# A change to a kernel

A Trainium2 kernel in raw Bass. Each change is traced through the code before it is run; then its result is given, and at the end why.

## The inputs

From the reference program:

~~~python
kernel_name = 'mk_prb_d4_jaxref_r8_2ae51d'
~~~

The reference program's inputs, by name, type and shape:

~~~text
L0_attn_x: float32 [16, 256, 128]
L0_attn_log_A: float32 [128, 64]
L0_attn_B_param: float32 [128, 64]
L0_attn_C_param: float32 [128, 64]
L0_attn_D_param: float32 [128]
L0_attn_log_dt: float32 [128]
L0_attn_ln_gamma: float32 [128]
L0_attn_ln_beta: float32 [128]
L0_attn_W_out: float32 [128, 128]
L0_attn_b_out: float32 [128]
L0_ffn_ln_scale: float32 [128]
L0_ffn_ln_bias: float32 [128]
L0_ffn_gate_w: float32 [8, 128]
L0_ffn_Wg: float32 [8, 128, 256]
L0_ffn_Wu: float32 [8, 128, 256]
L0_ffn_Wd: float32 [8, 256, 128]
L0_ffn_sWg: float32 [128, 256]
L0_ffn_sWu: float32 [128, 256]
L0_ffn_sWd: float32 [256, 128]
L1_attn_Wq: float32 [128, 128]
L1_attn_Wk: float32 [128, 128]
L1_attn_Wv: float32 [128, 128]
L1_attn_Wo: float32 [128, 128]
L1_attn_bo: float32 [128]
L1_ffn_w_gate: int32 [384, 128]
L1_ffn_w_up: int32 [384, 128]
L1_ffn_w_down: int32 [128, 384]
L2_attn_Wq: float32 [128, 128]
L2_attn_bq: float32 [128]
L2_attn_Wk: float32 [128, 128]
L2_attn_bk: float32 [128]
L2_attn_Wv: float32 [128, 128]
L2_attn_bv: float32 [128]
L2_attn_Wo: float32 [128, 128]
L2_attn_bo: float32 [128]
L2_ffn_w1_w: float32 [512, 128]
L2_ffn_w1_s: float32 [512]
L2_ffn_w2_w: float32 [512, 128]
L2_ffn_w2_s: float32 [512]
L2_ffn_h1_w: float32 [512, 512]
L2_ffn_h1_s: float32 [512]
L2_ffn_h2_w: float32 [512, 512]
L2_ffn_h2_s: float32 [512]
L2_ffn_w3_w: float32 [128, 512]
L2_ffn_w3_s: float32 [128]
L3_attn_Wq: float32 [128, 128]
L3_attn_Wk: float32 [128, 128]
L3_attn_Wv: float32 [128, 128]
L3_attn_Wo: float32 [128, 128]
L3_ffn_cn_w1: float32 [128, 128]
L3_ffn_cn_b1: float32 [128]
L3_ffn_cn_w2: float32 [128, 64]
L3_ffn_cn_b2: float32 [64]
L3_ffn_cn_w3: float32 [64, 32]
L3_ffn_cn_b3: float32 [32]
L3_ffn_cn_w4: float32 [32, 1]
L3_ffn_cn_b4: float32 [1]
L3_ffn_gc_w1: float32 [128, 64]
L3_ffn_gc_b1: float32 [64]
L3_ffn_gc_w2: float32 [64, 32]
L3_ffn_gc_b2: float32 [32]
L3_ffn_gc_w3: float32 [32, 1]
L3_ffn_gc_b3: float32 [1]
L3_ffn_adaptive_range: float32 [1]
~~~

## The kernel

This version passes the check below. Parts that the changes do not touch are left out, as marked.

~~~python
from collections import namedtuple
from contextlib import ExitStack
import concourse.bass as bass
from concourse import mybir
F32 = mybir.dt.float32
F16 = mybir.dt.float16
I32 = mybir.dt.int32
ALU = mybir.AluOpType
ACT = mybir.ActivationFunctionType
AX = mybir.AxisListType
P = 128
BATCH, SEQ, DM = 16, 256, 128
TILES = BATCH * SEQ // P
CHUNK = 512
NCH = BATCH * SEQ // CHUNK
TPC = CHUNK // P
NST = 64
NE = 8
INTER = 256
IT = INTER // P
HEADS, HD = 16, 8
# ... lines 22 to 26 left out
def sl(i, n):
    return bass.ds(i, n)
def spread(ap, dims):
    return bass.AP(tensor=ap.tensor, offset=ap.offset, ap=[list(ap.ap[0])] + dims)
class Program:
    def __init__(self, nc, ctx, dram, out):
        self.nc, self.ctx, self.dram, self.out = nc, ctx, dram, out
        self.stage_sems = ExitStack()
        self.used = []
    def sem(self, name):
        s = self.stage_sems.enter_context(self.nc.semaphore(name))
# ... lines 38 to 48 left out
    def sb(self, name, shape, dt=F32, ctx=None):
        return (ctx or self.ctx).enter_context(self.nc.sbuf_tensor(name, shape, dt))
KPAD = SEQ + P
# ... lines 52 to 59 stand in the diff
ROW, SENT = DM + 16, DM + 2
HT = TILES // 2
HALF_QUADS = -(-((TOKENS + NE * (P - 1)) // P) // TPC)
QUADS, HALF_BLOCKS = 2 * HALF_QUADS, HALF_QUADS * TPC
BLOCKS = QUADS * TPC
BLANKS = 6
QUARTERS = 4
TW = 4
NO_ROW = 2.0 * TOKENS
XR, YR = 4, 8
# ... lines 70 to 73 left out
def set_stacked_rows(sp, k, tag, keys, done):
    rows = k.dram["stack_rows"][keys].unsqueeze(1).to_broadcast([P, BATCH, SEQ])
    sp.dma_start(k.stacked[tag][keys][:, 3], rows).then_inc(done, 16)
def layer0(k, ctx):
    nc, d = k.nc, k.dram
    sb = lambda name, shape, dt=F32: k.sb(name, shape, dt, ctx=ctx)
    shared = sb("gate_up_then_rows", [P, 2 * (NE + 1) * INTER])
# ... lines 81 to 84 left out
    w_out, gate = sb("w_W_out", [P, DM]), sb("w_gate", [P, NE])
# ... lines 86 to 90 left out
    xh, xl = sb("ex_x_hi", [P, BATCH * SEQ], F16), sb("ex_x_lo", [P, BATCH * SEQ], F16)
    lags_i, lags = sb("lags_i", [P, 2, KD], I32), sb("lags", [P, 2, KD])
    order_i, order = sb("order_i", [P, NE], I32), sb("order", [P, NE])
    marks_i, marks = sb("marks_i", [P, HT + TILES + BLOCKS], I32), sb("marks", [P, HT + BLOCKS])
    filled_levels, block_of = marks[:, 0:HT], marks[:, HT:HT + BLOCKS]
    before, ones16 = sb("tokens_ahead", [P, P], F16), sb("ones16", [P, P], F16)
    ones, anti = sb("ones", [P, P]), sb("anti_triangle", [P, P])
    dt, ea, nr, cb = sb("ssm_dt", [P, 1]), sb("ssm_ea", [P, NST]), sb("ssm_nr", [P, NST]), sb("ssm_cb", [P, NST])
# ... lines 99 to 110 stand in the diff
    red, inv, top = sb("gate_red", [P, TILES]), sb("gate_inv", [P, TILES]), sb("gate_top", [P, 2, TILES])
    chosen = sb("gate_chosen", [P, TILES * NE], F16)
    weight = sb("gate_weight", [P, 2, TILES])
# ... lines 114 to 130 stand in the diff
    ids, row_weight = sb("rows_back_to", [P, YR, TPC], U32), sb("rows_weight", [P, YR, TPC])
    xqh, xql = (xh[:, m * 2 * CHUNK:(m + 1) * 2 * CHUNK].rearrange("p (m t) -> p m t", m=2) for m in range(2))
    ysc = [slots[:, m] for slots in (xl[:].bitcast(F32).rearrange("p (m b c) -> p m b c", m=YR // 2, c=DM),
                                     powers_then_toeplitz[:].rearrange("p (m b c) -> p m b c", m=YR // 2, c=DM))
           for m in range(YR // 2)]
    st, mv, std, rstd = k.st, k.mv, k.std, k.rstd
    rows_in = nc.dram_tensor("expert_rows", (BLOCKS * P, ROW), F32).ap()
    rows_out = nc.dram_tensor("expert_outs", (2 * TOKENS, DM), F32).ap()
# ... lines 139 to 146 left out
    ea_done, step = k.sem("ssm_pre"), k.sem("ssm_step")
# ... lines 148 to 150 left out
    prepared, logits_done = k.sem("gate_prepared"), k.sem("gate_logits")
    raw_mm, raw_copied = k.sem("gate_raw"), [k.sem(f"gate_raw_copied{m}") for m in range(2)]
# ... lines 153 to 159 stand in the diff
    t_in = [k.sem(f"conv_toeplitz{m}") for m in range(TW)]
    rows_back, folded = k.sem("kernel_rows_back"), k.sem("W_out_folded")
    sums_mm, sums_copied, bias_mm, bias_ready = k.sem("kernel_sums"), k.sem("kernel_sums_copied"), k.sem("beta_out"), k.sem("beta_out_ready")
    c_mm, y_copied, y_stored = k.sem("conv_mm"), k.sem("conv_y"), [k.sem(f"conv_stored{m}") for m in range(2)]
    yc_in, o_mm, o_added = [k.sem(f"out_in{m}") for m in range(2)], k.sem("out_mm"), k.sem("out_added")
    gate_mm, up_mm, sg_ready, h_ready = k.sem("ex_gate"), k.sem("ex_up"), k.sem("ex_silu"), k.sem("ex_h")
    down_mm, acc_done = k.sem("ex_down"), k.sem("ex_acc")
    xg_in, q_turned = [k.sem(f"rows_in{m}") for m in range(XR)], k.sem("rows_turned")
    q_hi, q_lo, ids_done = k.sem("rows_hi_done"), k.sem("rows_lo_done"), k.sem("rows_ids")
    out_copied, send_turn = k.sem("expert_out_copied"), k.sem("send_turn")
    out_sent = [k.ctx.enter_context(nc.semaphore(f"expert_out_sent{m}")) for m in range(YR)]
    yg_in, sum_mm = [k.sem(f"outs_in{c}") for c in range(NCH)], k.sem("outs_summed")
    GB, UB, OB, CB = (0, 1), (2, 3), (4, 5), (6, 7)
    LOGITS, RANKS, RATES, KB, RAW, ROWS_B = 4, 5, 3, (7, 6), (6, 7), 6
    PARTS = (slice(NE * INTER, N_EX * INTER), slice(0, NE * INTER))
    lg = k.ps[:, LOGITS, 0:TILES * NE].rearrange("p (t e) -> p t e", e=NE)
    lg_parts = k.ps[:, LOGITS, 0:TILES * NE].rearrange("p (g c t e) -> p g c t e", g=2, c=4, e=NE)
# ... lines 177 to 184 stand in the diff
        return z[:, t, 0:DM]
    def chunk(c):
        return sl(c * CHUNK, CHUNK)
    with nc.Block() as block:
        @block.sync
        def _(sp):
# ... lines 191 to 193 left out
            def everywhere(dst, src, sem):
                sp.dma_start(dst[:], bass.AP(tensor=src.tensor, offset=src.offset, ap=[[0, P], [1, DM]])).then_inc(sem, 16)
# ... lines 196 to 222 left out
            sp.dma_start(w_out[:], d["W_outT"]).then_inc(wout_in, 16)
            sp.wait_ge(ids_set, 3)
            sp.dma_start(rows_in.rearrange("(p n) w -> p (n w)", p=P).rearrange("p (m w) -> p m w", m=BLANKS),
                         no_row.unsqueeze(1).to_broadcast([P, BLANKS, BLANK])).then_inc(rows_blank, 16)
            sp.wait_ge(zero_set, 1)
            sp.dma_start(k.kpad[:, SEQ:KPAD], zero[:]).then_inc(k_stored, 16)
            sp.wait_ge(k_copied, 2)
            for j in range(4):
# ... lines 231 to 246 stand in the diff
                    sp.wait_ge(q_turned, q - XR + 1)
# ... lines 248 to 282 stand in the diff
            arrived, late = k.late[1]
            for q in range(QUADS):
                if q + XR == HALF_QUADS:
                    wait_rows(1)
                if q + XR < QUADS:
                    load_rows(q + XR)
# ... lines 289 to 305 left out
        def _(pool):
# ... lines 307 to 318 left out
            pool.iota(marks_i[:, 0:HT], pattern=[[P, HT]], base=0, channel_multiplier=0).then_inc(ids_set, 1)
            pool.iota(marks_i[:, HT:HT + BLOCKS], pattern=[[1, BLOCKS]], base=0,
                      channel_multiplier=0).then_inc(ids_set, 1)
            pool.memset(no_row, NO_ROW).then_inc(ids_set, 1)
            pool.iota(marks_i[:, HT + BLOCKS:], pattern=[[P, TILES]], base=0, channel_multiplier=1).then_inc(ids_set, 1)
            pool.wait_ge(ids_set, 4)
            pool.tensor_copy(marks[:], marks_i[:, 0:HT + BLOCKS]).then_inc(ids_set, 1)
            pool.tensor_copy(z[:, :, DM], marks_i[:, HT + BLOCKS:]).then_inc(ids_set, 1)
            pool.memset(zero[:], 0.0).then_inc(zero_set, 1)
            pool.memset(z[:, :, SENT:], 0.0).then_inc(ids_set, 1)
# ... lines 329 to 335 stand in the diff
            pool.memset(ones[:], 1.0)
            pool.memset(anti[:], 1.0).then_inc(const, 1)
# ... lines 338 to 347 left out
            QT2 = TILES // QUARTERS
            def send_rows(half, group):
                n, first_tile = group * TPC // HT, half * HT + group * TPC % HT
# ... lines 351 to 365 stand in the diff
                pool.wait_ge(out_copied, q + 3)
                pool.sem_inc(send_turn, 1)
                for b in range(TPC):
                    pool.indirect_dma_start(rows_out, bass.IndirectOffsetOnAxis(ap=ids[:, r, b:b + 1], axis=0),
                                            ysc[r][:, b, :], None, bounds_check=2 * TOKENS - 1,
                                            oob_is_err=False).then_inc(out_sent[r], 16)
            GROUPS = 2 * HT // TPC
            for group in range(GROUPS):
                send_rows(0, group)
            for group in range(5):
                send_rows(1, group)
# ... lines 377 to 381 left out
        def _(act):
            act.sem_inc(y_copied, 2)
            act.sem_inc(out_copied, 2)
            act.sem_inc(sg_ready, 2)
            def copy_turned(c):
                act.wait_ge(turned, 4 * c + 4)
                act.activation(k.xT[:, c * CHUNK:(c + 1) * CHUNK], k.ps[:, OB[c % 2], :], ACT.Copy).then_inc(xT_ready, 1)
            def high_parts(m):
                act.wait_ge(gu_in[m], 32)
                for n in "gu":
                    act.activation(w_hi[n][:, PARTS[m]], wg[n][:, PARTS[m]], ACT.Copy).then_inc(w_hi_done, 1)
# ... lines 393 to 396 left out
            for q in range(XQ):
# ... lines 398 to 403 left out
                if q == 2:
                    act.wait_ge(rate_mm, 1)
                    act.activation(rate_T[:], rates, ACT.Copy).then_inc(rate_copied, 1)
# ... lines 407 to 410 left out
            act.activation(raw[:, 0, :], k.ps[:, RAW[0], :], ACT.Copy).then_inc(raw_copied[0], 1)
# ... lines 412 to 416 left out
            for c in range(NCH):
                at = slice(c * CHUNK, (c + 1) * CHUNK)
                act.activation(xh[:, at], k.xT[:, at], ACT.Copy).then_inc(hi_done, 1)
            act.wait_ge(chain, 4)
            act.activation(pr[:], pr[:], ACT.Exp).then_inc(exped, 1)
            def second_norm(tiles):
                for t in tiles:
                    act.activation(u[t % 2][:, t // 2, :], zt(t), ACT.Copy, scale=s2[:, t:t + 1]).then_inc(u_ready, 1)
# ... lines 425 to 432 left out
            for half in range(2):
                act.activation(kn[:, half, :], k.ps[:, KB[half], 0:SEQ], ACT.Copy).then_inc(k_copied, 1)
            def copy_y(step):
# ... lines 436 to 446 stand in the diff
            second_norm(range(TILES // 2, TILES))
            act.wait_ge(slots_ready, 2)
            for c in range(4):
# ... lines 450 to 452 left out
                copy_y(of_two(c))
            with act.Fori(0, NCH // 2 - 2) as i:
# ... lines 455 to 463 stand in the diff
                if not isinstance(a, int) or a * 4 + r:
                    act.wait_ge(up_mm, a * 8 + (NCH + r - 1) * IT)
                act.activation(xqh[:, r % 2], k.ps[:, ROWS_B, :], ACT.Copy).then_inc(q_hi, 1)
            def copy_out(q):
# ... lines 468 to 471 left out
                for b in range(TPC):
                    ins = act.activation(ysc[r][:, b, :], k.ps[:, OB[q % 2], b * P:b * P + P], ACT.Copy,
# ... lines 474 to 484 left out
            for c in range(NCH):
                act.wait_ge(stats_done, TILES + c * TPC + TPC)
                act.activation(k.x[:, c * TPC:c * TPC + TPC, :], k.ps[:, c, :].rearrange("p (t c) -> p t c", c=P),
                               ACT.Copy).then_inc(x_copied, 1)
        @block.tensor
        def _(pe):
            pe.sem_inc(down_mm, 2)
            def rate_turns():
                pe.wait_ge(step, 2)
# ... lines 494 to 498 left out
            def logits(c):
                pe.wait_ge(xT_ready, c + 1)
                rows = slice(32 * (c % 4), 32 * (c % 4) + NE)
# ... lines 502 to 504 left out
            def turn_logits():
                for m in range(2):
                    pe.wait_ge(raw_copied[m], 1)
                    for t in range(TPC):
                        pe.matmul(lg_parts[:, m, :, t, :], raw[:, m, t * P:t * P + P], pick_rows, start=True, stop=True,
                                  skip_group_check=True)
                pe.matmul(lb, bias[:], gate[:], start=True, stop=True, skip_group_check=True).then_inc(logits_done, 1)
# ... lines 512 to 526 left out
            def kernel_sums():
# ... lines 528 to 537 left out
                for half in range(2):
                    for j in range(4):
                        o = k.ps[32 * j:32 * j + KD, KB[half], 0:SEQ].rearrange("p (c b) -> p c b", b=KD)[:, :, KD - 1]
                        row = (half * 4 + j) * KD
                        ins = pe.matmul(o, at_zero[:], d_row[:, row:row + KD], start=False, stop=True,
                                        skip_group_check=True)
                ins.then_inc(k_mm, 1)
            def ranks():
# ... lines 546 to 549 left out
                pe.matmul(totals, ones16[:], chosen[:], start=True, stop=True, skip_group_check=True).then_inc(rank_mm, 1)
# ... lines 551 to 557 left out
            def gate_up(c):
                pe.wait_ge(hi_done, c + 1)
                pe.wait_ge(lo_done, c + 1)
                for it in range(IT):
                    pe.wait_ge(sg_ready, c * IT + it + 1)
                    product(GB[it], "g", it, c).then_inc(gate_mm, 1)
                    pe.wait_ge(h_ready, c * IT + it + 1)
                    product(UB[it], "u", it, c).then_inc(up_mm, 1)
            def down(m, made, own=None):
                pe.wait_ge(h_ready, made + 2)
                for t in range(TPC):
                    for it in range(IT):
                        at = NE * INTER + it * DM if own is None else own[t * IT + it]
                        ins = pe.matmul(k.ps[:, OB[m], t * P:t * P + P], h[:, m, it, t * P:t * P + P],
                                        wd[:, sl(at, DM)], start=(it == 0), stop=(it == IT - 1), skip_group_check=True)
                ins.then_inc(down_mm, 1)
            def shared_down(c, m):
                pe.wait_ge(acc_done, c + 1)
                down(m, c * IT + IT)
# ... lines 577 to 591 stand in the diff
                pe.wait_ge(rows_back, 16)
                pe.wait_ge(y_copied, STEPS + 2)
                for n in range(2):
                    ins = pe.matmul(k.ps[:, CB[1], n * DM:n * DM + DM], kernel_rows[:, n * P:n * P + P], w_beta[:],
                                    start=True, stop=True)
                ins.then_inc(sums_mm, 1)
            def beta_out():
                pe.wait_ge(sums_copied, 1)
                pe.matmul(k.ps[:, CB[1], 0:DM], anti[:], sums[:, DM:2 * DM], start=True, stop=True)
                pe.matmul(k.ps[:, CB[1], DM:2 * DM], anti[:], sums[:, 0:DM], start=True, stop=False)
# ... lines 602 to 613 stand in the diff
            kernel_sums()
            ranks()
# ... lines 616 to 630 stand in the diff
                if not isinstance(a, int) or a * 4 + r:
                    pe.wait_ge(q_lo, a * 4 + r)
                for b in range(TPC):
                    ins = pe.transpose(k.ps[:, ROWS_B, b * P:b * P + P], xg[:, r, b, 0:DM], k.ident[:])
                ins.then_inc(q_turned, 1)
            def gate_up_rows(quad, own, it):
                a, r = quad
                n = a * 8 + (NCH + r) * IT + it
                for name, bank, free, made in (("g", GB[it], sg_ready, gate_mm), ("u", UB[it], h_ready, up_mm)):
                    pe.wait_ge(free, n + 1)
                    for b in range(TPC):
                        o, x_hi, x_lo = k.ps[:, bank, b * P:b * P + P], xqh[:, r % 2, b * P:b * P + P], xql[:, r % 2, b * P:b * P + P]
                        hi, lo = (part[name][:, sl(own[b * IT + it], P)] for part in (w_hi, w_lo))
# ... lines 644 to 669 left out
            pe.wait_ge(y_copied, STEPS + 2)
# ... lines 671 to 717 left out
        def _(dve):
# ... lines 719 to 747 left out
            def rows(a):
# ... lines 749 to 752 left out
            for q in range(XQ):
                if q + 1 < XQ:
                    statistics(q + 1)
                if q == 1:
                    dve.wait_ge(ea_done, 2)
                    dve.tensor_scalar(nr[:], ea[:], dt[:, 0:1], -1.0, ALU.mult, ALU.mult).then_inc(step, 1)
                    dve.wait_ge(ssm_in, 32)
                    dve.scalar_tensor_tensor(out=cb[:], in0=B[:], scalar=dt[:, 0:1], in1=C[:],
                                             op0=ALU.mult, op1=ALU.mult).then_inc(step, 1)
# ... lines 762 to 770 left out
            for n in range(2):
                dve.tensor_tensor(powers[:, n], rate_T[:, 0, :].unsqueeze(2).to_broadcast([P, P // 2, KD]),
                                  lags[:, n, :].unsqueeze(1).to_broadcast([P, P // 2, KD]), ALU.mult).then_inc(arg_ready, 1)
# ... lines 774 to 816 left out
            def slots():
                dve.wait_ge(rank_mm, 1)
                link(dve.tensor_copy(so_far[:, 0, :, 8:, :], totals.rearrange("p (h t e) -> p h t e", h=2, e=NE)))
                for i in range(4):
                    back = 1 << i
# ... lines 822 to 827 left out
                for i in range(3):
                    back = 1 << i
# ... lines 830 to 855 left out
            def fold():
                dve.wait_ge(wout_in, 16)
                dve.wait_ge(ln_in, 48)
                dve.tensor_scalar(w_beta[:], w_out[:], beta[:, 0:1], None, ALU.mult).then_inc(folded, 1)
                dve.wait_ge(folded, 1)
                dve.tensor_scalar(w_out[:], w_out[:], gamma[:, 0:1], None, ALU.mult).then_inc(folded, 1)
# ... lines 862 to 867 left out
            def shared_gated(step):
                a, m = step
                for it in range(IT):
                    gated(m, it, a * 4 + m * IT + it, a * 2 + m - 1 if it == 0 else None)
            def take(step):
# ... lines 873 to 881 stand in the diff
                a, m = chunk_of
                at = four(a * 2 + m)
# ... lines 884 to 886 left out
                dve.tensor_tensor(both, both, y_bias.unsqueeze(1).to_broadcast([P, 2, 2 * DM]), ALU.add).then_inc(x_plus, 1)
            def add(step):
                a, m = step
                dve.wait_ge(down_mm, a * 2 + m + 3)
                xc = k.x[:, four(a * 2 + m), :]
                dve.tensor_tensor(xc, xc, k.ps[:, OB[m], :].rearrange("p (t c) -> p t c", c=P),
                                  ALU.add).then_inc(acc_done, 1)
# ... lines 894 to 900 left out
            def rows_low(quad):
# ... lines 902 to 908 left out
                dve.tensor_copy(ids[:, q % YR, :], xg[:, r, :, DM]).then_inc(ids_done, 1)
# ... lines 910 to 915 left out
            def copy_sums():
                dve.wait_ge(sums_mm, 1)
                dve.tensor_copy(sums, k.ps[:, CB[1], 0:2 * DM]).then_inc(sums_copied, 1)
            def bias_rows():
                dve.wait_ge(bias_mm, 1)
                dve.tensor_tensor(y_bias.rearrange("p (h d) -> p h d", h=2),
                                  k.ps[:, CB[1], 0:2 * DM].rearrange("p (h d) -> p h d", h=2),
                                  b_out[:].unsqueeze(1).to_broadcast([P, 2, DM]), ALU.add).then_inc(bias_ready, 1)
# ... lines 924 to 931 left out
            def low_part(c):
                at = slice(c * CHUNK, (c + 1) * CHUNK)
                dve.wait_ge(hi_done, c + 1)
                dve.tensor_tensor(xl[:, at], k.xT[:, at], xh[:, at], ALU.subtract).then_inc(lo_done, 1)
# ... lines 936 to 944 left out
            shared_gated((0, 0))
            dve.wait_ge(u_ready, TILES)
            for m in range(2):
                take((0, m))
# ... lines 949 to 951 left out
            shared_gated((0, 1))
            low_parts(1)
# ... lines 954 to 969 stand in the diff
            gated(0, 0, NCH * IT, NCH - 1)
# ... lines 971 to 1008 left out
def front(k, at, z_out, wq, wk, wv, aggregated):
# ... lines 1010 to 1047 left out
    def act_program(act):
# ... lines 1049 to 1051 left out
        def evacuate(c):
            for n, bank in enumerate((Q_B[c % 2], K_B[c % 2])):
# ... lines 1054 to 1056 left out
                act.activation(hi[:, c % HB, n, :], k.ps[:, bank, :], ACT.Copy).then_inc(hi_done, 1)
            act.wait_ge(v_mm, c + 1)
            act.activation(k.v[:, c * TPC:c * TPC + TPC, :], k.ps[:, V_B[c % 2], :].rearrange("p (t c) -> p t c", c=P),
                           ACT.Copy).then_inc(v_done, 1)
        for c in range(NCH):
            act.wait_ge(turned, c * TPC + TPC)
            act.activation(k.xT[:, c * CHUNK:(c + 1) * CHUNK], k.ps[:, T_B[c % 2], :], ACT.Copy).then_inc(xT_ready, 1)
# ... lines 1064 to 1120 left out
def attend(k, at, first, wo, bo, st, later=None, prepare=None, filling=None, ahead=None):
# ... lines 1122 to 1131 left out
    t_in = [k.sem(f"{tag}_tin{m}") for m in range(2)]
# ... lines 1133 to 1154 left out
        first = 4 if opening(batch) and g % 2 else 0
# ... lines 1156 to 1166 left out
    def sp_program(sp):
# ... lines 1168 to 1174 left out
        def load_k(batch):
# ... lines 1176 to 1178 left out
            sp.dma_start(kst[m][:], src).then_inc(t_in[m], 16)
        def load_q(batch):
# ... lines 1181 to 1183 left out
            for q in range(4):
                sp.dma_start(qbl[m][32 * q:32 * q + 32, :, q, :], src[32 * q:32 * q + 32]).then_inc(t_in[m], 16)
        def step(new, mid, old, done):
# ... lines 1187 to 1200 left out
    def pool_program(pool):
# ... lines 1202 to 1221 left out
        def step(new, mid, old, done):
# ... lines 1223 to 1230 left out
    def pe_program(pe):
# ... lines 1232 to 1241 left out
        def scores(batch, g):
# ... lines 1243 to 1253 left out
            for at, keys in ((0, P), (P, SEQ)):
                for j in range(4):
                    rows = slice(32 * j, 32 * j + 32)
                    pe.matmul(k.ps[:, banks.start + j, at:at + keys], qst[m][rows, g, at:at + P], ksc[m][rows, g, 0:keys],
                              start=(at == 0), stop=False, skip_group_check=True)
            for quarter in range(4):
                for j in range(4):
                    rows, cols = slice(32 * j, 32 * j + 32), slice(32 * quarter, 32 * quarter + 32)
# ... lines 1262 to 1266 left out
        def scores_T(batch, g, block):
# ... lines 1268 to 1272 left out
            elif m == 0 and n < 6:
                pe.wait_ge(s_free, 1 + BATCH * NG)
# ... lines 1275 to 1279 left out
        def values(batch, g):
# ... lines 1281 to 1285 left out
            for j in range(4):
                o = k.ps[32 * j:32 * j + 32, PV_B, 0:SEQ]
                pe.matmul(o[:, P:SEQ], va[m][:, 1, 4 * g + j, :], p1[:, g, j, :], start=(g % 2 == 0), stop=False,
                          skip_group_check=True)
                ins = pe.matmul(o, va[m][:, 0, 4 * g + j, :], p0[:, g, j, :], start=False, stop=(g % 2 == 1),
                                skip_group_check=True)
# ... lines 1292 to 1324 left out
        def step(new, mid, old, done):
            ahead = closing(old)
            for g in range(NG):
                if g == 0 and new is not None:
                    pe.wait_ge(s_in[new[1]], new[0] * 32 + 32)
                if g == 0 and old is not None:
                    pe.wait_ge(t_in[old[1]], old[0] * 80 + 80)
# ... lines 1332 to 1365 left out
    def act_program(act):
# ... lines 1367 to 1369 left out
        def step(new, mid, old, done):
            def turned_back(g):
                if g == 0 and mid is not None:
# ... lines 1373 to 1376 left out
                    act.activation(mT[:], k.ps[0:HEADS, CT_B, 0:SEQ], ACT.Copy).then_inc(m_copied, 1)
                if g == 2 and done is not None:
# ... lines 1379 to 1381 left out
                    act.activation(cT[:], k.ps[:, CT_B, SEQ:2 * SEQ], ACT.Copy).then_inc(back_copied, 1)
# ... lines 1383 to 1401 left out
    def dve_program(dve):
# ... lines 1403 to 1419 left out
        def normalize(batch):
# ... lines 1421 to 1426 left out
            dve.tensor_tensor(cn[:].rearrange("p t (h d) -> p (t h) d", d=HD), ct[:, :, 0:HD],
                              rden[:].unsqueeze(2).to_broadcast([P, 2 * HEADS, HD]), ALU.mult).then_inc(norm_done, 1)
# ... lines 1429 to 1436 left out
        def step(new, mid, old, done):
# ... lines 1438 to 1469 left out
class FirstChunk:
    def __init__(self, k, at, made):
        self.k, self.at, self.made = k, at, made
# ... lines 1473 to 1475 left out
    def high_part(self, act):
        for m in range(HB):
            act.wait_ge(self.at.stored[m], (NCH - m + HB - 1) // HB * 64)
        act.activation(self.xh[:, 0, :], self.k.xT[:, 0:CHUNK], ACT.Copy).then_inc(self.xh_done, 1)
    def low_part(self, dve):
        dve.wait_ge(self.xh_done, 1)
        dve.tensor_tensor(self.xl[:, 0, :], self.k.xT[:, 0:CHUNK], self.xh[:, 0, :], ALU.subtract).then_inc(self.xl_done, 1)
    def products(self, pe, t, m):
        k, at = self.k, slice(t * P, t * P + P)
        for bank, name, made in ((t, "f1_gate", self.gate_mm), (KT1 + t, "f1_up", self.up_mm)):
# ... lines 1486 to 1499 left out
def ffn1(k, own, attention, later, norm, st):
# ... lines 1501 to 1504 left out
    own.exponentials, own.exponentials_made = attention.p_ready, 2 + BATCH * 12
# ... lines 1506 to 1530 left out
    def pool_program(pool):
# ... lines 1532 to 1535 left out
        pool.wait_ge(attention.cx_ready, 2 + 2 * BATCH)
# ... lines 1537 to 1542 left out
    def pe_program(pe):
# ... lines 1544 to 1551 left out
        def down(c):
# ... lines 1553 to 1555 left out
            pe.wait_ge(attention.x_added, 1 + BATCH)
# ... lines 1557 to 1566 left out
    def act_program(act):
        def high_part(c):
            act.activation(xh[:, c[1], :], k.xT[:, sl((c[0] * 2 + c[1]) * CHUNK, CHUNK)], ACT.Copy).then_inc(xh_done, 1)
# ... lines 1570 to 1585 left out
    def dve_program(dve):
# ... lines 1587 to 1602 left out
        def down(c):
# ... lines 1604 to 1609 left out
            for t in range(TPC):
                dve.bn_stats(k.st[:, sl(i * TPC + t, 1), :], k.x[:, sl(i * TPC + t, 1), :]).then_inc(stats_done, 1)
# ... lines 1612 to 1642 left out
        at = self.tiles(half)
# ... lines 1644 to 1646 left out
        at = self.tiles(half)
# ... lines 1648 to 1669 left out
        at = sl(c * CHUNK, CHUNK)
        dve.tensor_tensor(self.xl[:, at], self.k.ps[:, bank, :], self.xh[:, at], ALU.subtract).then_inc(self.lo_done, 1)
def layer2(k, norm, before, kk, v, st):
# ... lines 1673 to 1681 left out
    c_mm, g2_done, d_mm, x_added = k.sem("f2_c"), k.sem("f2_g2"), k.sem("f2_d"), k.sem("f2_x")
# ... lines 1683 to 1712 left out
    def pe_program(pe):
# ... lines 1714 to 1718 left out
        def chunk(i, m, last):
# ... lines 1720 to 1730 left out
            def gate_up(t):
                if t < 2:
                    pe.wait_ge(g2_done, i * 4 + 4)
                else:
                    pe.wait_ge(h_ready, 2 + i * 4 + t - 1)
                from_x(t % 2, "w1", t).then_inc(a_mm, 1)
                from_x(2 + t % 2, "w2", t).then_inc(a_mm, 1)
# ... lines 1738 to 1792 left out
    def act_program(act):
        act.sem_inc(g2_done, 4)
        act.wait_ge(prep, 2)
        def chunk(i, m, last):
            def take(n, dst, b):
                act.wait_ge(q_mm, i * 3 + n + 1)
                act.activation(dst, bank(W_B[n]), ACT.Identity, bias=w[b][:, 0:1]).then_inc(copied, 1)
# ... lines 1800 to 1804 left out
            def high_part(t):
                act.wait_ge(h_ready, 2 + i * 4 + t + 1)
                act.wait_ge(b_mm, i * 4 + 4)
                act.activation(h1_hi[:, t, :], h1[:, t, :], ACT.Copy).then_inc(hi1_done, 1)
# ... lines 1809 to 1828 left out
            act.activation(mx[:], bank(W_B[0]), ACT.Copy).then_inc(m_cp, 1)
            if not last:
                norm.high_part(act, i + 1, OUT_B)
            for t in range(KT2):
                act.wait_ge(b_mm, 4 + i * 4 + t + 1)
                act.wait_ge(c_mm, i * 4 + 4)
# ... lines 1835 to 1839 left out
            for t in range(KT2):
                act.wait_ge(c_mm, 4 + i * 4 + t + 1)
# ... lines 1842 to 1848 left out
    def dve_program(dve):
# ... lines 1850 to 1855 left out
        def chunk(i, m, last):
# ... lines 1857 to 1903 left out
            dve.wait_ge(c_mm, i * 4 + 4)
# ... lines 1905 to 1959 left out
GT = GC * TPC
# ... lines 1961 to 1998 left out
    own = BATCH // 2
    sums = k.z8[:].rearrange("p a b -> p (a b)").rearrange("p (b t) -> p b t", b=own)
    n = 4
    for half in range(2):
# ... lines 2003 to 2020 left out
def coupling(k, net, attention, z, st):
    nc, w = k.nc, k.w
    G = range(GROUPS)
    beta, bank, chunk = k.beta, net.bank, net.chunk
# ... lines 2025 to 2030 left out
    HT = GT // 2
# ... lines 2032 to 2041 left out
    def pe_program(pe):
        def net_product(n):
            inner = (net.mean, net.h1, net.h2)[n]
            if n == 0:
                pe.wait_ge(net.prepared, PREPARED)
                pe.wait_ge(attention.cx_ready, 2 + 2 * BATCH)
# ... lines 2048 to 2084 left out
        def opening():
# ... lines 2086 to 2093 left out
            pe.wait_ge(attention.x_added, 1 + BATCH)
# ... lines 2095 to 2122 left out
    def act_program(act):
# ... lines 2124 to 2142 left out
        def copy_back(g, y, c):
            act.wait_ge(t_mm[g], y * GC + c + 1)
            act.activation(chunk(g, c), bank(g, c), ACT.Copy).then_inc(back_done[g], 1)
# ... lines 2146 to 2246 left out
    def pool_program(pool):
        for g in G:
            at = slice(g * GT, g * GT + GT)
            pool.wait_ge(attention.x_added, 1 + BATCH)
# ... lines 2251 to 2254 left out
        for quarter in range(2):
# ... lines 2256 to 2258 left out
    def sp_program(sp):
# ... lines 2260 to 2265 left out
        for quarter in range(2):
            sp.wait_ge(x_final_by_pool, quarter + 1)
            store(GT + quarter * TPC, TPC)
        for quarter in range(2):
            sp.wait_ge(x_final, 3 + quarter)
# ... lines 2271 to 2358 left out
        at = Heads(k, "at1", a)
        k.v = k.sb("v_all1", [P, TILES, DM], ctx=a)
        first = front(k, at, None, w["a1q"], w["a1k"], w["a1v"], True)
# ... lines 2362 to 2410 left out
def build(nc, dram, out):
    with ExitStack() as ctx:
        k = Program(nc, ctx, dram, out)
        k.ps = ctx.enter_context(nc.psum_tensor("banks", [P, 8, 512], F32))
        k.x = k.sb("x_res", [P, TILES, DM])
        k.xT = k.sb("xnT", [P, BATCH * SEQ])
        k.ident, k.shifted16 = k.sb("ident", [P, P]), k.sb("shifted_ident16", [P, P + 2 * SHIFT], F16)
        k.mask_qk = k.sb("mask_qk", [P, 2, P], F16)
        k.eps = k.sb("eps", [P, 1])
        k.zero16 = k.sb("zero16", [P, ZEROS], F16)
# ... lines 2421 to 2427 stand in the diff
        def weight(c, name, shape, src, dt=F32):
            k.w[name] = k.sb("w_" + name, shape, dt, ctx=c)
# ... lines 2430 to 2432 left out
        def everywhere(c, name, src):
            weight(c, name, [P, DM], bass.AP(tensor=src.tensor, offset=src.offset, ap=[[0, P], [1, DM]]))
        k.late = {}
        for layer, declare in ((1, lambda: layer1_weights(k, ctx, weight, everywhere)),
# ... lines 2437 to 2439 left out
            k.late[layer] = (ctx.enter_context(nc.semaphore(f"weights{layer}_arrived")), k.loads)
# ... lines 2441 to 2450 left out
_OUTS = [((BATCH, SEQ, DM), "float32")]
# ... lines 2452 to 2455 left out
def kernel(**inputs):
# ... lines 2457 to 2463 left out
    for layer, name in ((1, "L1_attn_Wo"), (3, "a3oT")):
        rows = arrays.pop(name).reshape(2, 2, 4, HD, DM)
# ... lines 2466 to 2492 left out
    dram = {n: nc.dram_tensor(n, a.shape, mybir.dt.from_np(a.dtype), kind="ExternalInput").ap()
            for n, a in arrays.items()}
    shape, dtype = _OUTS[0]
# ... lines 2496 to 2499 left out
~~~

## The check

Each version is built for the chip and then run in the instruction-level simulator with its race detector on. The run must end, and the outputs must be finite and agree with the reference within bounds. A version can fail by a data race, a semaphore race, a deadlock, NaN or inf, wrong values, a read of memory that it has not written, or a refusal by the build. The simulator fills memory that was never written with NaN and refuses most reads of bytes that still belong to an earlier tile.

## Change 1, to the kernel above

~~~diff
--- before.py
+++ after.py
@@ -52,8 +52,11 @@
 XQ = 4
 QT = TILES // XQ
 PAIRS, N_EX = (NE + 1) * IT, NE + 1
-CH = 8
+CH = 16
 STEPS = DM // CH
+TB = P // 2
+NB = SEQ // TB
+TOE = CH // 2 * SEQ
 KD = 16
 U32 = mybir.dt.uint32
 TOKENS = BATCH * SEQ
@@ -99,12 +102,14 @@
     rate_T = sb("ssm_rate_T", [P, 2, P // 2])
     powers_then_toeplitz = sb("ssm_powers", [P, 2 * (P // 2) * KD])
     powers = powers_then_toeplitz[:].rearrange("p (h c b) -> p h c b", h=2, b=KD)
-    xg = shared[:, CH * SEQ:CH * SEQ + XR * TPC * SENT].rearrange("p (m b w) -> p m b w", m=XR, w=SENT)
+    xg = shared[:, TOE:TOE + XR * TPC * SENT].rearrange("p (m b w) -> p m b w", m=XR, w=SENT)
     kn = sb("ssm_k", [P, 2, SEQ])
     d_row, at_zero = sb("ssm_d_row", [1, P]), sb("ssm_at_zero", [1, KD])
     u = [k.w[n][:].rearrange("p k o -> p (k o)").rearrange("p (b d) -> p b d", d=DM) for n in ("h1", "h2")]
     zero = sb("ssm_zero", [P, P])
-    u_now = sb("conv_u_now", [P, 2, CH, 3 * BATCH])
+    u_columns = CH // 2 * (2 * NB - 1) * BATCH
+    u_now = [a[:, 0:u_columns].rearrange("p (c n) -> p c n", c=CH // 2)
+             for a in (sb("conv_u_now", [P, u_columns])[:], k.z8[:].rearrange("p t d -> p (t d)"))]
     v2, std2, s2 = sb("second_var", [P, TILES]), sb("second_std", [P, TILES]), sb("second_rstd", [P, TILES])
     gs, bias = sb("gate_scaled", [P, NE]), sb("gate_bias", [P, P])
     pr, first, second, tmp = (sb(f"gate_{n}", [P, TILES, NE]) for n in ("p", "first", "second", "tmp"))
@@ -114,17 +119,17 @@
     slot_f, slot = sb("slot_f", [P, TILES]), sb("slot", [P, 2, TILES], U32)
     ends = sb("expert_ends", [P, 2, 2, 4 + NE])
     map_f, expert_map = sb("expert_map_f", [1, BLOCKS]), sb("expert_map", [1, BLOCKS, IT], I32)
-    toe = [a.rearrange("p (c t) -> p c t", c=CH) for a in (powers_then_toeplitz[:], k.xT[:, 0:CH * SEQ],
-                                                          k.xT[:, CH * SEQ:2 * CH * SEQ], shared[:, 0:CH * SEQ])]
+    toe = [a.rearrange("p (c t) -> p c t", t=SEQ) for a in (powers_then_toeplitz[:], k.xT[:, 0:TOE],
+                                                           k.xT[:, TOE:2 * TOE], shared[:, 0:TOE])]
     yg = [a[:, 0:NCH * CHUNK].rearrange("p (m k t c) -> p m k t c", m=4, k=2, c=DM) for a in (k.xT, shared)]
-    ysb = sb("conv_ysb", [P, 2, 2, P])
     yc = sb("conv_chunk", [P, 2, CHUNK])
+    ysb = yc[:].rearrange("p m (n t) -> p m n t", n=2)
     so_far = sb("tokens_so_far", [P, 2, 2, 8 + HT, NE])[:]
     kernel_rows, sums, y_bias = (a[:].rearrange("p t e -> p (t e)") for a in (pr, tmp, second))
     scratch = yc[:].rearrange("p a b -> p (a b)")
     levels = scratch[:, 0:NE * TILES].rearrange("p (h e j) -> p h e j", h=2, e=NE)
     pos = scratch[:, NE * TILES:2 * NE * TILES].rearrange("p (t e) -> p t e", e=NE)
-    passed = scratch[0:1, 0:BLOCKS * NE].rearrange("p (h b e) -> p h b e", h=2, e=NE)
+    passed = so_far.rearrange("p m h t e -> p (m h t e)")[0:1, 0:BLOCKS * NE].rearrange("p (h b e) -> p h b e", h=2, e=NE)
     sg, h = sb("ex_sg", [P, 2, CHUNK]), sb("ex_h_sb", [P, 2, IT, CHUNK])
     BLANK = BLOCKS * ROW // BLANKS
     no_row = h[:].rearrange("p a b c -> p (a b c)")[:, 0:BLANK]
@@ -153,7 +158,7 @@
     chain, exped, chosen_set, rank_mm = k.sem("gate_chain"), k.sem("gate_exp"), k.sem("gate_chosen"), k.sem("gate_ranks")
     slots_ready, map_ready = k.sem("slots_ready"), k.sem("map_ready")
     rows_blank, id_moved = k.sem("rows_blank"), k.sem("id_moved")
-    rows_sent = [k.ctx.enter_context(nc.semaphore(f"rows_sent{m}")) for m in range(QUARTERS)]
+    rows_sent = [k.ctx.enter_context(nc.semaphore(f"rows_sent{m}")) for m in range(TILES // TPC)]
     x_plus, w_hi_done, w_lo_done = k.sem("x_plus"), k.sem("w_hi"), k.sem("w_lo")
     hi_done, lo_done = k.sem("ex_xh"), k.sem("ex_xl")
     u_ready, u_taken, x_copied = k.sem("conv_u"), k.sem("conv_u_taken"), k.sem("x_copied")
@@ -177,8 +182,8 @@
     pick_rows = k.ident[:].rearrange("p (c f) -> p c f", f=32)[:, :, 0:NE]
     lb = k.ps[:, LOGITS, TILES * NE:TILES * NE + NE]
     ahead, totals = (k.ps[:, RANKS, m * TILES * NE:(m + 1) * TILES * NE] for m in range(2))
-    yv = k.yT.rearrange("(s g j) n t -> s (j n) g t", g=2, j=4)
-    assert yv.shape[1] == P
+    yv = k.yT.rearrange("n (s h q g) t -> s q n h (g t)", h=2, q=2, g=CH // 4)
+    y_by_batch = k.yT.rearrange("(i b) d t -> d b i t", b=BATCH)
     rates = k.ps[:, RATES, 0:P].rearrange("p (s c) -> p s c", s=2)
     raw = sg
     def zt(t):
@@ -231,16 +236,20 @@
                 dst = bass.AP(tensor=k.kpad.tensor, offset=j * KPAD, ap=[[KD, KD], [4 * KPAD, 2 * KD], [1, KD]])
                 sp.dma_start(dst, kn[32 * j:32 * j + KD].rearrange("p h (c b) -> p (h c) b", b=KD)).then_inc(k_stored, 16)
             sp.wait_ge(k_stored, 80)
-            lagged = bass.AP(tensor=k.kpad.tensor, offset=0, ap=[[CH * KPAD, STEPS], [1, P], [KPAD, CH], [1, SEQ]])
-            def toeplitz(step):
-                a, m = step
-                sp.dma_start(toe[m].unsqueeze(1), lagged[sl(a * TW + m, 1)].rearrange("s p c t -> p s c t")).then_inc(t_in[m], 16)
-            def store_y(s, m):
+            lagged = [bass.AP(tensor=k.kpad.tensor, offset=n * (CH // 2) * KPAD,
+                              ap=[[CH * KPAD, STEPS], [1, TB], [KPAD, CH // 2], [1, SEQ]]) for n in range(2)]
+            def toeplitz(s):
+                m = s % TW
+                for n in range(2):
+                    sp.dma_start(toe[m][n * TB:n * TB + TB], lagged[n][s]).then_inc(t_in[m], 16)
+            def store_y(s):
+                m = s % 2
                 sp.wait_ge(y_copied, s + 3)
-                sp.dma_start(yv[sl(s, 1)].rearrange("s n g t -> (s n) g t"), ysb[:, m]).then_inc(y_stored[m], 16)
+                for q in range(2):
+                    sp.dma_start(yv[s, q], ysb[q * TB:q * TB + TB, m]).then_inc(y_stored[m], 16)
             def wait_rows(half):
-                for quarter in (2 * half, 2 * half + 1):
-                    sp.wait_ge(rows_sent[quarter], 2 * TILES // QUARTERS * 16)
+                for m in range(half * HT // TPC, (half + 1) * HT // TPC):
+                    sp.wait_ge(rows_sent[m], 2 * TPC * 16)
             def load_rows(q):
                 a, r = of_four(q)
                 if a:
@@ -248,35 +257,33 @@
                     sp.wait_ge(ids_done, q - XR + 1)
                 src = rows_in[q * CHUNK:q * CHUNK + CHUNK, 0:SENT].rearrange("(b p) w -> p b w", p=P)
                 sp.dma_start(xg[:, r], src).then_inc(xg_in[r], 16)
-            toeplitz((0, 0))
+            toeplitz(0)
             sp.wait_ge(raw_mm, 2)
             sp.wait_ge(lo_done, NCH // 2)
-            toeplitz((0, 1))
+            toeplitz(1)
             sp.wait_ge(lo_done, NCH)
-            toeplitz((0, 2))
+            toeplitz(2)
             sp.wait_ge(w_lo_done, 4)
-            toeplitz((0, 3))
+            toeplitz(3)
             sp.wait_ge(slots_ready, 2)
             sp.dma_start(kernel_rows, k.kpad[:, 0:SEQ]).then_inc(rows_back, 16)
-            with sp.Fori(0, STEPS // TW - 1) as i:
-                for m in range(TW):
-                    sp.wait_ge(c_mm, i * TW + m + 1)
-                    toeplitz((i + 1, m))
-                    store_y(i * TW + m, m % 2)
-            for s in range(STEPS - TW, STEPS - 2):
-                store_y(s, s % 2)
+            for s in range(STEPS - TW):
+                sp.wait_ge(c_mm, s + 1)
+                toeplitz(s + TW)
+                store_y(s)
+            for s in range(STEPS - TW, STEPS):
+                store_y(s)
             wait_rows(0)
             for q in range(XR):
                 load_rows(q)
-            for s in range(STEPS - 2, STEPS):
-                store_y(s, s % 2)
             for m in range(2):
-                sp.wait_ge(y_stored[m], STEPS // 2 * 16)
+                sp.wait_ge(y_stored[m], STEPS // 2 * 32)
             def load_y(c):
                 if c >= 2:
                     sp.wait_ge(o_mm, c - 1)
-                sp.dma_start(yc[:, c % 2].rearrange("d (h n) -> d h n", h=2),
-                             k.yT.rearrange("d (h b) t -> d h (b t)", h=2)[:, :, 2 * c * P:(2 * c + 2) * P]).then_inc(yc_in[c % 2], 16)
+                for b in range(2):
+                    sp.dma_start(yc[:, c % 2, b * SEQ:b * SEQ + SEQ].rearrange("d (i t) -> d i t", i=NB),
+                                 y_by_batch[:, 2 * c + b]).then_inc(yc_in[c % 2], 16)
             sp.wait_ge(map_ready, IT)
             load_y(0)
             load_y(1)
@@ -329,7 +336,8 @@
             pool.memset(k.zero16[:], 0.0)
             pool.memset(ones16[:], 1.0).then_inc(const, 1)
             pool.memset(before[:], 1.0).then_inc(const, 1)
-            pool.memset(u_now[:, :, :, 0:BATCH], 0.0)
+            for m in range(2):
+                pool.memset(u_now[m][:, :, 0:(NB - 1) * BATCH], 0.0)
             pool.memset(at_zero[:, 0:KD - 1], 0.0)
             pool.memset(at_zero[:, KD - 1:KD], 1.0).then_inc(zero_set, 1)
             pool.memset(k.mask_qk[:], 0.0).then_inc(const, 1)
@@ -351,15 +359,17 @@
                 quarter, at = first_tile // QT2, slice(first_tile, first_tile + QT2)
                 pool.wait_ge(slots_ready, n + 1)
                 if n and first_tile % QT2 == 0:
-                    pool.wait_ge(rows_sent[quarter], QT2 * 16)
+                    for m in range(first_tile // TPC, (first_tile + QT2) // TPC):
+                        pool.wait_ge(rows_sent[m], TPC * 16)
                     pool.tensor_scalar(z[:, at, DM], z[:, at, DM], float(TOKENS), None, ALU.add).then_inc(id_moved, 1)
                     pool.tensor_copy(z[:, at, DM + 1], weight[:, 1, at]).then_inc(id_moved, 1)
                     pool.wait_ge(id_moved, 2 * quarter + 2)
                 for t in range(first_tile, first_tile + TPC):
                     pool.indirect_dma_start(rows_in, bass.IndirectOffsetOnAxis(ap=slot[:, n, t:t + 1], axis=0),
-                                            z[:, t, :], None).then_inc(rows_sent[quarter], 16)
-                if not half:
-                    pool.wait_ge(rows_sent[quarter], (n * QT2 + first_tile % QT2 + TPC) * 16)
+                                            z[:, t, :], None).then_inc(rows_sent[first_tile // TPC], 16)
+                if not half and group:
+                    n, m = divmod(group - 1, HT // TPC)
+                    pool.wait_ge(rows_sent[m], (n + 1) * TPC * 16)
             def send_outs(q):
                 r = q % YR
                 pool.wait_ge(ids_done, q + 1)
@@ -436,11 +446,13 @@
                 a, m = step
                 act.wait_ge(c_mm, a * 2 + m + 1)
                 if not isinstance(a, int) or a >= 1:
-                    act.wait_ge(y_stored[m], a * 16)
-                bank = k.ps[:, CB[m], :]
-                back = bass.AP(tensor=bank.tensor, offset=bank.offset + P - 1,
-                               ap=[list(bank.ap[0]), [P, 2], [-1, P]])
-                act.activation(ysb[:, m], back, ACT.Copy).then_inc(y_copied, 1)
+                    act.wait_ge(y_stored[m], a * 32)
+                for n in range(2):
+                    bank = k.ps[:, CB[n], :]
+                    back = bass.AP(tensor=bank.tensor, offset=bank.offset + TB - 1,
+                                   ap=[list(bank.ap[0]), [TB, CH // 4], [-1, TB]])
+                    ins = act.activation(ysb[:, m, n, :].rearrange("p (g t) -> p g t", t=TB), back, ACT.Copy)
+                ins.then_inc(y_copied, 1)
             def silus(c):
                 for it in range(IT):
                     silu(c * IT + it, it)
@@ -455,9 +467,6 @@
                 for m in range(2):
                     silus(i * 2 + m + 4)
                     copy_y((i + 2, m))
-            with act.Fori(0, (STEPS - NCH) // 2) as i:
-                for m in range(2):
-                    copy_y((i + NCH // 2, m))
             def rows_high(quad):
                 a, r = quad
                 act.wait_ge(q_turned, a * 4 + r + 1)
@@ -577,15 +586,19 @@
             def convolve(step):
                 a, w = step
                 m = w % 2
-                pe.wait_ge(t_in[w], a * 16 + 16)
-                pe.wait_ge(u_taken, a * (2 * TW) + w * 2 + 2)
-                pe.wait_ge(y_copied, a * TW + w + 1)
-                for c in range(CH):
-                    g, j = c // 4, c % 4
-                    o = k.ps[32 * j:32 * j + 32, CB[m], g * P:g * P + P]
-                    pe.matmul(o, u_now[:, m, c, BATCH:3 * BATCH], toe[w][:, c, P:SEQ], start=True, stop=False, skip_group_check=True)
-                    ins = pe.matmul(o, u_now[:, m, c, 0:2 * BATCH], toe[w][:, c, 0:P], start=False, stop=True,
-                                    skip_group_check=True)
+                pe.wait_ge(t_in[w], a * 32 + 32)
+                pe.wait_ge(u_taken, a * TW + w + 1)
+                pe.wait_ge(y_copied, a * TW + w + 2)
+                for g in range(CH // 4):
+                    for lag in range(NB):
+                        first = (NB - 1 - lag) * BATCH
+                        for q in range(2):
+                            for n in range(2):
+                                rows, c = slice(n * TB, n * TB + TB), q * (CH // 4) + g
+                                ins = pe.matmul(k.ps[q * TB:q * TB + TB, CB[n], g * TB:g * TB + TB],
+                                                u_now[m][rows, c, first:first + NB * BATCH],
+                                                toe[w][rows, c, (NB - 1 - lag) * TB:(NB - lag) * TB],
+                                                start=(lag == 0), stop=(lag == NB - 1), skip_group_check=True)
                 ins.then_inc(c_mm, 1)
             def beta_sums():
                 pe.wait_ge(folded, 2)
@@ -602,12 +615,10 @@
                 pe.matmul(k.ps[:, CB[1], DM:2 * DM], ones[:], sums[:, DM:2 * DM], start=False, stop=True).then_inc(bias_mm, 1)
             def project_out(chunk_of):
                 a, m = chunk_of
-                pe.wait_ge(yc_in[m], a * 16 + 16)
+                pe.wait_ge(yc_in[m], a * 32 + 32)
                 pe.wait_ge(o_added, a * 2 + m + 1)
                 for t in range(TPC):
-                    half, b = t % 2, t // 2
-                    at = (half * 2 + b) * P
-                    ins = pe.matmul(k.ps[:, CB[1], t * P:t * P + P], yc[:, m, at:at + P], w_out[:],
+                    ins = pe.matmul(k.ps[:, CB[1], t * P:t * P + P], yc[:, m, t * P:t * P + P], w_out[:],
                                     start=True, stop=True)
                 ins.then_inc(o_mm, 1)
             turn_logits()
@@ -616,15 +627,12 @@
             pe.wait_ge(w_lo_done, 2)
             pe.wait_ge(wds_in, 16)
             pe.wait_ge(k_copied, 2)
-            with pe.Fori(0, NCH // TW) as i:
-                for w in range(TW):
-                    gate_up(i * TW + w)
-                    convolve((i, w))
+            for c in range(NCH):
+                gate_up(c)
+                convolve((c // TW, c % TW))
+                if c == 0:
                     pe.wait_ge(slots_ready, 2)
-                    shared_down(i * TW + w, w % 2)
-            with pe.Fori(0, (STEPS - NCH) // TW) as i:
-                for w in range(TW):
-                    convolve((i + NCH // TW, w))
+                shared_down(c, c % 2)
             def turn_rows(quad):
                 a, r = quad
                 pe.wait_ge(xg_in[r], a * 16 + 16)
@@ -873,9 +881,12 @@
                 a, m = step
                 if not isinstance(a, int) or a:
                     dve.wait_ge(c_mm, a * 2 + m - 1)
-                for n, half in enumerate(u):
-                    dve.tensor_copy(u_now[:, m, :, (n + 1) * BATCH:(n + 2) * BATCH],
-                                    half[:, :, sl(a * (2 * CH) + m * CH, CH)].rearrange("p b c -> p c b")).then_inc(u_taken, 1)
+                for n in range(2):
+                    for i in range(NB):
+                        own = u[i // 2][i % 2 * TB:i % 2 * TB + TB, :, sl(a * (2 * CH) + m * CH + n * (CH // 2), CH // 2)]
+                        ins = dve.tensor_copy(u_now[m][n * TB:n * TB + TB, :, (NB - 1 + i) * BATCH:(NB + i) * BATCH],
+                                              own.rearrange("p b c -> p c b"))
+                ins.then_inc(u_taken, 1)
             def four(c):
                 return sl(c * TPC, TPC)
             def residual(chunk_of):
@@ -954,16 +965,16 @@
             take((1, 0))
             add((0, 1))
             take((1, 1))
-            with dve.Fori(0, NCH // 2 - 1) as i:
+            with dve.Fori(0, NCH // 2 - 2) as i:
                 for m in range(2):
                     shared_gated((i + 1, m))
                     take((i + 2, m))
                     add((i + 1, m))
+            for m in range(2):
+                shared_gated((NCH // 2 - 1, m))
+                add((NCH // 2 - 1, m))
             map_blocks()
             fold()
-            with dve.Fori(0, (STEPS - NCH) // 2 - 1) as i:
-                for m in range(2):
-                    take((i + NCH // 2 + 1, m))
             dve.wait_ge(acc_done, NCH + 2)
             rows_low((0, 0))
             copy_sums()
@@ -2421,7 +2432,7 @@
         k.st, k.mv = k.sb("ln_stats", [P, TILES, 6]), k.sb("ln_mv", [P, TILES, 2])
         k.std, k.rstd, k.z8 = k.sb("ln_std", [P, TILES]), k.sb("ln_rstd", [P, TILES]), k.sb("ln_z", [P, 8, DM])
         k.kpad = nc.dram_tensor("kernel_padded", (DM, KPAD), F32).ap()
-        k.yT = nc.dram_tensor("conv_out", (DM, TILES, P), F32).ap()
+        k.yT = nc.dram_tensor("conv_out", (NB * BATCH, DM, TB), F32).ap()
         k.stacked = {tag: tuple(nc.dram_tensor(f"{tag}_{n}_stacked", (P, ROWS, BATCH, SEQ), F16).ap() for n in "qk")
                      for tag in ("at1", "at3")}
         k.w, k.loads, k.w_hi, k.w_lo = {}, [], {}, {}
~~~

### Trace

1. The hunks, in order.
   - Constants: `CH` 8→16, so `STEPS` 16→8; new `TB`=64, `NB`=4, `TOE`=2048.
   - Buffers: `xg` offset; `u_now` becomes one SBUF tensor plus a view of `k.z8`; `toe` views; `ysb` becomes a view of `yc`; `passed` moves from `scratch` to `so_far`.
   - `rows_sent` goes from 4 to 8 semaphores.
   - `yv`, `y_by_batch` and `k.yT` are reshaped.
   - SP: two DMAs per toeplitz, store and `load_y`; loops unrolled; `wait_rows` changed.
   - Pool: memset of `u_now`, waits in `send_rows`.
   - ACT: `copy_y` reads banks 6 and 7; trailing loop removed.
   - PE: `convolve` in 64×64 tiles; `project_out`; loops.
   - DVE: `take`, one `u_taken` per step, loop bounds.

2. Sizes. `TOE` = 8*256 = 2048, equal to the old `CH * SEQ`. `powers_then_toeplitz` has 2*64*16 = 2048 columns, `k.xT` has 4096, and `xg` starts where it did. `u_columns` = 8*7*16 = 896, which fits z8's 8*128 = 1024. SBUF changes by +512 bytes for `u_now` and −2048 bytes for the dropped `ysb`, so space shrinks. `BLOCKS` is 80, so `passed` needs 640 columns; `so_far` has 2*2*24*8 = 768. These fit.

3. Is the convolution still the same sum? In the old code, lag 0 used columns P..SEQ with reversed output, so kpad[x] holds kernel lag 255−x, and x≥256 is the zero pad. Now x = (3−lag)*64 + t' + p, hence kernel lag = 64*lag + (63−t') − p. `back` reverses t' within 64. The stationary slice begins at (3−lag)*16. Output block i' therefore reads u block i'−lag, and negative blocks hit columns 0:48, which pool zeroes. The largest x is 318, below `KPAD` 384 and written by the zero store. The largest DRAM row is 7*16+8+7 = 127. The values agree.

4. Channels. Channel in a step = n*8 + q*4 + g. `take` copies channels from `a*32 + m*16 + n*8` into partitions n*64, and `lagged[n]` starts 8 rows further. Output goes to partitions q*64, bank `CB[n]`, columns g*64. `yv` splits channels as (s h q g) with h=n; g has stride 64 and t has 64 entries, so (g t) merges to 256. `ysb[q*64.., m]` is [64, 2, 256], and so is `yv[s, q]`. Rows are (i b) in both `u_now` and `y_by_batch`. `load_y` puts batch 2c+b at columns b*256 with time blocks in order, so column t*128 is tile 4c+t, the output tile order.

5. Do two row tiles write one bank? The Trainium skill's PSUM page warns that different row tiles on one bank and quadrant collide. n=0 (rows 0–63) writes only bank 6, and n=1 only bank 7. The two q tiles take different quadrants.
   Does `start` clear a live group? For one g, each (q, n) has its own bank and quadrants. Lag 0 clears the rest of that bank, but earlier g columns have finished and keep their data. Stationary and moving slices share start partitions. Closed.

6. Bank reuse. Both banks are now used every step. Step s waits `y_copied` ≥ s+2; with the initial 2, that means s copies, through step s−1. Step 0 needs 2, step 4 needs 6, step 7 needs 9. The increment sits on the second activation, and the PSUM page gives ScalarE a strict FIFO. `beta_sums` waits `STEPS + 2` = 10, all eight copies. The first `turn_rows` call on bank 6 is left out; a `y_copied` wait of `STEPS + 2` is printed on that queue after the definitions.

7. Copies and stores. ACT copies steps 0..3, then `Fori(0, 2)` copies (2,0)..(3,1), steps 4..7. Step 2 waits `y_stored[0]` 32, step 7 waits `y_stored[1]` 96. Each step adds 2*16, and the copy holds back the next pair, so increments of different steps cannot mix. SP stores 0..3, then 4..7, and waits 4*32 = 128 on each.
   `yc` is thus free before `load_y(0)`. Its earlier `levels` and `pos` use ends before `act.wait_ge(slots_ready, 2)`, as far as printed lines tell; `passed`, used late, has moved out. Whether `map_blocks` also reads old `so_far` data is in lines left out.

8. Toeplitz. Step s waits `t_in[w]` a*32+32: 32 for steps 0..3, 64 for 4..7. SP issues s+4 only after `c_mm` ≥ s+1, so step s has read the buffer and its 32 increments were seen. `yc_in` is alike: a*32+32, with `load_y(c)` held by `o_mm` c−1.

9. `take`. Calls are (0,0),(0,1),(1,0),(1,1), then `Fori(0, 2)` gives steps 4..7. Step 4 waits `c_mm` 3, step 7 waits 6, so step s−2 has finished with that buffer. `u_taken` rises once per step and PE waits s+1. Gated and add run 1+1+4+2 = 8 times, so `acc_done` keeps its total. Each copy has one input over 64 partitions, starting at 0 or 64.
   Does `k.z8` hold anything in this layer? Printed users are later layers. Its zeros come from pool before `zero_set`, the same signal that covers `u_now[0]`. Left-out lines could touch z8, but none printed in this layer does.

10. Deadlock. PE at c=1 needs copy 0. ACT needs `c_mm` 1, which convolve 0 gives with take 0 and toeplitz 0. Copy 2 needs store 0, issued by SP after toeplitz 3 and 4; toeplitz 3 waits `w_lo_done` 4, as before. DVE's take 3 needs `c_mm` 2, requiring copy 0 only. In the loop, take s+2 needs convolve s, which needs copy s−1; ACT does that before silu s+1. No cycle appears. The `slots_ready` wait moved into c=0 still holds later, since the count does not fall.

11. Row sends. Half 0, group 1 waits `rows_sent[0]` ≥ 64; group 4 waits [0],[1] ≥ 64 before changing z tiles 0..7, and its tail waits [3] ≥ 64; group 5's tail waits [0] ≥ 128; group 6 waits [2],[3] before changing tiles 8..15. In half 1, group 4 waits [4],[5] at 64. Each semaphore totals 2*4*16 = 128, and `wait_rows` asks for that on 0..3, then 4..7. Second-pass increments always follow a wait for 64. Four more semaphores are needed; the total cannot be formed.

12. Weighing. The riskiest new access is ACT's read of both banks 6 and 7 each step against the next convolution, closed by `pe.wait_ge(y_copied, a * TW + w + 2)`. The reuse of `yc` as `ysb` is closed by `y_stored` at 128 and `slots_ready`. Doubt remains only over left-out uses of z8, `so_far` and bank 6. The forecast is a pass.

Verdict before the run: it passes the check (chance of passing: 80 in 100).

### Result

The version passed the check. It also gave the right result on a Trainium2 chip.

## Why change 1 passed

A near version failed with a semaphore race:

~~~text
SemaphoreRace: Pool (I-338) waits for semaphore $155 rows_sent0 >= 64, which can be met by Pool (I-314) (incremented it to 16), Pool (I-317) (incremented it to 32), Pool (I-320) (incremented it to 48), Pool (I-323) (incremented it to 64) and also by Pool (I-327) (incremented it to 80), Pool (I-330) (incremented it to 96), Pool (I-333) (incremented it to 112), Pool (I-336) (incremented it to 128): on hardware the wait may pass after either.
~~~

From that version to this one (the hunks that bear on the fault; one other is left out):

~~~diff
--- before.py
+++ after.py
@@ -159,5 +159,5 @@
     slots_ready, map_ready = k.sem("slots_ready"), k.sem("map_ready")
     rows_blank, id_moved = k.sem("rows_blank"), k.sem("id_moved")
-    rows_sent = [k.ctx.enter_context(nc.semaphore(f"rows_sent{m}")) for m in range(QUARTERS)]
+    rows_sent = [k.ctx.enter_context(nc.semaphore(f"rows_sent{m}")) for m in range(TILES // TPC)]
     x_plus, w_hi_done, w_lo_done = k.sem("x_plus"), k.sem("w_hi"), k.sem("w_lo")
     hi_done, lo_done = k.sem("ex_xh"), k.sem("ex_xl")
@@ -249,6 +249,6 @@
                     sp.dma_start(yv[s, q], ysb[q * TB:q * TB + TB, m]).then_inc(y_stored[m], 16)
             def wait_rows(half):
-                for quarter in (2 * half, 2 * half + 1):
-                    sp.wait_ge(rows_sent[quarter], 2 * TILES // QUARTERS * 16)
+                for m in range(half * HT // TPC, (half + 1) * HT // TPC):
+                    sp.wait_ge(rows_sent[m], 2 * TPC * 16)
             def load_rows(q):
                 a, r = of_four(q)
@@ -360,5 +360,6 @@
                 pool.wait_ge(slots_ready, n + 1)
                 if n and first_tile % QT2 == 0:
-                    pool.wait_ge(rows_sent[quarter], QT2 * 16)
+                    for m in range(first_tile // TPC, (first_tile + QT2) // TPC):
+                        pool.wait_ge(rows_sent[m], TPC * 16)
                     pool.tensor_scalar(z[:, at, DM], z[:, at, DM], float(TOKENS), None, ALU.add).then_inc(id_moved, 1)
                     pool.tensor_copy(z[:, at, DM + 1], weight[:, 1, at]).then_inc(id_moved, 1)
@@ -366,8 +367,8 @@
                 for t in range(first_tile, first_tile + TPC):
                     pool.indirect_dma_start(rows_in, bass.IndirectOffsetOnAxis(ap=slot[:, n, t:t + 1], axis=0),
-                                            z[:, t, :], None).then_inc(rows_sent[quarter], 16)
+                                            z[:, t, :], None).then_inc(rows_sent[first_tile // TPC], 16)
                 if not half and group:
-                    n, first_tile = (group - 1) * TPC // HT, (group - 1) * TPC % HT
-                    pool.wait_ge(rows_sent[first_tile // QT2], (n * QT2 + first_tile % QT2 + TPC) * 16)
+                    n, m = divmod(group - 1, HT // TPC)
+                    pool.wait_ge(rows_sent[m], (n + 1) * TPC * 16)
             def send_outs(q):
                 r = q % YR
~~~

The place most easily broken is the delayed tail wait in `send_rows`. The passing kernel waited for each half-0 group straight after issuing it; now group g's tail waits for group g−1, so two groups' DMAs are in flight.

In the near version tiles 0..7 shared `rows_sent[quarter]`. Group 0's four DMAs take `rows_sent0` to 64 (I-314 to I-323) and group 1's to 128 (I-327 to I-336). I-338 then waits for 64, which the message says either set can meet. The rule comes from the message and agrees with the Trainium skill's DMA page: a DMA's 16 increments come from engines that finish independently, so DMAs in flight on one semaphore can fill each other's count.

Here `.then_inc(rows_sent[first_tile // TPC], 16)` gives each four-tile group its own semaphore. Group 1's tail waits for `rows_sent[0]` at 64 while group 1 increments `rows_sent[1]`. The second pass adds to `rows_sent[0]` only in group 4, after that wait. Before `z` changes, group 4 waits for both [0] and [1] at 64, and `wait_rows` asks for 2*4*16 = 128 on each of four semaphores per half. In the older kernel the immediate tail wait kept the shared semaphore safe.

The trace in hindsight. The forecast was right. Step 11 decided it: it follows groups 1, 4, 5 and 6 and notes that second-pass increments follow a wait for 64. It does not say why a semaphore per quarter would fail under the delayed wait, and step 12 names the bank reads as riskiest instead. Steps 6, 7 and 9 rested partly on left-out lines for the next use of bank 6, for `so_far` and for `k.z8`; the pass shows no fault from them in this run.

To carry over. When a wait on DMA completion is moved behind the issue of the next group, check that the next group's DMAs increment a different semaphore or are ordered after the increments that the wait counts, and that any later reuse of the first one is ordered after the wait for its earlier count or after the increments that this wait counts.
